# A change to a kernel

A Trainium2 kernel in raw Bass. Each change is traced through the code before it is run; then its result is given, and at the end why.

## The inputs

From the reference program:

~~~python
kernel_name = 'mk_flamingo_gated_d1_seqx_r4_7e94e8'
~~~

The reference program's inputs, by name, type and shape:

~~~text
x: float32 [4, 512, 512]
ctx_1024: float32 [4, 512, 256]
g_xattn: float32 [1]
g_ffn: float32 [1]
L0_xattn_Wq: float32 [128, 256]
L0_xattn_bq: float32 [128]
L0_xattn_Wk: float32 [128, 256]
L0_xattn_bk: float32 [128]
L0_ffn_gate_w: float32 [1408, 512]
L0_ffn_up_w: float32 [1408, 512]
L0_ffn_down_w: float32 [512, 1408]
L0_ffn_gate_s: float32 [1408]
L0_ffn_up_s: float32 [1408]
L0_ffn_down_s: float32 [512]
~~~

## The kernel

This version passes the check below.

~~~python
import concourse.bass as bass
from concourse import mybir
from concourse.alu_op_type import AluOpType as ALU
from contextlib import ExitStack
P = 128
B, S, C, D, F = 4, 512, 256, 128, 1408
T = S // P
CT = C // P
NU = F // P
NP = 3 * T
EPS = 1e-5
HI, LO = 0, 1
Q, K = 0, 1
GATE, UP, DOWN = 0, 1, 2
W3 = 3
WARM_UP = 10
DMA = 16
EVENTS = [("unit", 1), ("unit", 2), ("unit", 3), ("unit", 4), ("unit", 5), ("turn", (0, 1)),
          ("unit", 6), ("turn", (2,)), ("unit", 7), ("turn", (3,)), ("unit", 8), ("unit", 9), ("unit", 10),
          ("unit", NU)]
LAST_EVENTS = [e for e in EVENTS if e[0] == "unit" and e[1] < NU]
NE = len(EVENTS)
NTURN = sum(e[0] == "turn" for e in EVENTS)
STATS_AFTER, NORM_AFTER = 2, 4
def flamingo_kernel(nc, x, xT, ctxT, wqk, bqk, gates, w3, scales, down_s, out):
    f32, f32r, i32 = mybir.dt.float32, mybir.dt.float32r, mybir.dt.int32
    ACT = mybir.ActivationFunctionType
    AX = mybir.AxisListType
    ds = bass.ds
    x_rows = x.rearrange("b (t p) n -> b p t n", p=P)
    out_rows = out.rearrange("b (t p) n -> b p t n", p=P)
    xT_rows = xT.rearrange("b (k p) l -> b p k l", p=P)
    ctxT_rows = ctxT.rearrange("b (c p) s -> b p c s", p=P)
    with ExitStack() as stack:
        def sb(name, shape, dt=f32):
            return stack.enter_context(nc.sbuf_tensor(name, shape, dt))
        def sem(name):
            return stack.enter_context(nc.semaphore(name))
        X = sb("X", [P, B * T, S])
        Whi = sb("Whi", [P, W3, T * F], f32r)
        wraw = sb("wraw", [P, W3, F])
        actT = sb("actT", [P, 2, 2, T, S], f32r)
        mixT = sb("mixT", [P, 2, T, S], f32r)
        work = sb("work", [P, T, S])
        xraw = sb("xraw", [P, T, S])
        craw = sb("craw", [P, CT, S])
        csp = sb("csp", [P, 2, CT, S], f32r)
        qks = sb("qks", [P, 2, 2, S], f32r)
        wqs = sb("wqs", [P, 2, 2, CT, D], f32r)
        dsb = sb("dsb", [P, S])
        ident = sb("ident", [P, P])
        ones = sb("ones", [P, 1])
        half = sb("half", [P, T])
        zero = sb("zero", [P, 1])
        start = sb("start", [P, 2])
        epst = sb("epst", [P, T])
        bias = sb("bias", [P, 2])
        g2 = sb("g2", [P, 2])
        tg = sb("tg", [P, 2])
        usc = sb("usc", [P, 2, NU])
        st = sb("st", [P, T, 6])
        mv = sb("mv", [P, T, 2])
        ve = sb("ve", [P, T])
        rs = sb("rs", [P, T])
        ms = sb("ms", [P, T])
        s1 = sb("s1", [P, B * T])
        nb = sb("nb", [P, B * T])
        nmax = sb("nmax", [P, T])
        rsum = sb("rsum", [P, T])
        rinv = sb("rinv", [P, T])
        odd = sb("odd", [P, NP])
        oddp = sb("oddp", [P, 1])
        flag = sb("flag", [1, 1], i32)
        wqraw = work[:, 0, :]
        hid = work[:, 2:4, :]
        scaled = [work[:, 0, :], work[:, 1, :], wraw[:, 0, F - S:F], wraw[:, 1, F - S:F]]
        Whi_flat = Whi[:, :, :].rearrange("p m f -> p (m f)")
        wlo_gu = csp[:, :, :, :].rearrange("p a c s -> p (a c s)")
        wlo_dn = qks[:, :, :, :].rearrange("p a c s -> p (a c s)")
        actf = actT[:, :, :, :, :].rearrange("p e a k s -> p (e a k s)")
        Xf = X[:, :, :].rearrange("p t n -> p (t n)")
        def fl(ap):
            return ap.bitcast(f32)
        sc = stack.enter_context(nc.psum_tensor("sc", [P, T, S], f32))
        slot = stack.enter_context(nc.psum_tensor("slot", [P, 2, 2, S], f32))
        ctx_in, wqk_in, small_in, xt_in, x_in, const_in = (sem(n) for n in (
            "ctx_in", "wqk_in", "small_in", "xt_in", "x_in", "const_in"))
        w_in = [sem(f"w_in{n}") for n in range(W3)]
        ident_set, ident_ready = sem("ident_set"), sem("ident_ready")
        wqk_hi, wqk_lo, ctx_hi, ctx_lo = sem("wqk_hi"), sem("wqk_lo"), sem("ctx_hi"), sem("ctx_lo")
        proj_done, qk_hi, qk_lo = sem("proj_done"), sem("qk_hi"), sem("qk_lo")
        score_done, max_ready, exp_done, inv_ready, attn_ready = (sem(n) for n in (
            "score_done", "max_ready", "exp_done", "inv_ready", "attn_ready"))
        turned, turned_hi, turned_lo = sem("turned"), sem("turned_hi"), sem("turned_lo")
        xt_hi, xt_lo = sem("xt_hi"), sem("xt_lo")
        stats_raw, stats_ready, pool_step, scale_ready, tanh_ready = (sem(n) for n in (
            "stats_raw", "stats_ready", "pool_step", "scale_ready", "tanh_ready"))
        xt_scaled, const_set = sem("xt_scaled"), sem("const_set")
        x1_added, mix_scaled, shifted, mix_done, mix_free = sem("x1_added"), sem("mix_scaled"), sem("shifted"), sem("mix_done"), sem("mix_free")
        w_hi, w_checked, odd_summed, odd_total, flag_ready, dsb_ready = (sem(n) for n in (
            "w_hi", "w_checked", "odd_summed", "odd_total", "flag_ready", "dsb_ready"))
        stats2_raw, stats2_ready, rstd2_ready, normed = (sem(n) for n in (
            "stats2_raw", "stats2_ready", "rstd2_ready", "normed"))
        slot_ready, slot_free, silu_done, hid_hi, hid_lo, down_done = (sem(n) for n in (
            "slot_ready", "slot_free", "silu_done", "hid_hi", "hid_lo", "down_done"))
        out_free, bank_done, y_ready, y_last, y_out = (sem(n) for n in ("out_free", "bank_done", "y_ready", "y_last", "y_out"))
        raw_in, wlo_gu_ready, wlo_dn_ready = sem("raw_in"), sem("wlo_gu_ready"), sem("wlo_dn_ready")
        block = stack.enter_context(nc.Block())
        def by_weights(eng, program):
            eng.wait_ge(flag_ready, 1)
            some = eng.value_load(flag[0:1, 0:1], min_val=0, max_val=1)
            with eng.If(some > 0):
                program(True)
            with eng.Else():
                program(False)
        def events(b, last):
            for j, (kind, what) in enumerate(LAST_EVENTS if last else EVENTS):
                yield kind, what, b * NE + 1 + j, (1 + j) % 2
        @block.sync
        def _(sp):
            def load_piece(j, n):
                sp.dma_start(wraw[:, n, :], w3[ds(W3 * j + n, 1)].rearrange("o p f -> (o p) f")).then_inc(w_in[n], DMA)
            sp.dma_start(wqraw.rearrange("p (m c d) -> p m c d", m=2, c=CT),
                         wqk.rearrange("m (c p) d -> p m c d", p=P)).then_inc(wqk_in, DMA)
            sp.dma_start(craw[:, :, :], ctxT_rows[0]).then_inc(ctx_in, DMA)
            sp.dma_start(bias[:, :], bqk).then_inc(small_in, DMA)
            sp.dma_start(g2[:, :], gates.partition_broadcast(P)).then_inc(small_in, DMA)
            def load_context(b):
                sp.wait_ge(ctx_lo, b)
                sp.dma_start(craw[:, :, :], ctxT_rows[ds(b, 1)].rearrange("o p c s -> (o p) c s")).then_inc(ctx_in, DMA)
            def load_x(b):
                sp.wait_ge(x_in, b * DMA)
                sp.dma_start(Xf[:, ds(b * (T * S), T * S)].rearrange("p (t n) -> p t n", n=S),
                             x_rows[ds(b, 1)].rearrange("o p t n -> (o p) t n")).then_inc(x_in, DMA)
            def loads(b, more):
                if more:
                    load_context(b + 2)
                sp.wait_ge(xt_lo, (b + 1) * T)
                sp.dma_start(xraw[:, :, :], xT_rows[ds(b + 1, 1)].rearrange("o p k l -> (o p) k l")).then_inc(xt_in, DMA)
                for n in range(W3):
                    sp.wait_ge(w_checked, b * W3 + n + 1)
                    load_piece(b + 1, n)
                    if n == 0 and more:
                        load_x(b + 2)
            sp.dma_start(xraw[:, :, :], xT_rows[0]).then_inc(xt_in, DMA)
            load_context(1)
            sp.dma_start(X[:, 0:T, :], x_rows[0]).then_inc(x_in, DMA)
            load_piece(0, 0)
            sp.dma_start(usc[:, :, :].rearrange("p a u -> p (a u)"), scales).then_inc(const_in, DMA)
            sp.dma_start(dsb[:, :], down_s.partition_broadcast(P)).then_inc(const_in, DMA)
            load_piece(0, 1)
            load_piece(0, 2)
            load_x(1)
            with sp.Fori(0, B - 2) as b:
                loads(b, True)
            loads(B - 2, False)
            def phase_b(general):
                def raw_weights(b, i):
                    u, c = b * NU + i, (i % NU) * P
                    if not isinstance(b, int) or u > 0:
                        sp.wait_ge(wlo_dn_ready, u)
                    for m in (GATE, UP):
                        sp.dma_start(wraw[:, m, 0:T * P].rearrange("p (k c) -> p k c", c=P),
                                     w3[m * T:(m + 1) * T, :, c:c + P].rearrange("k p c -> p k c")).then_inc(raw_in, DMA)
                    for q in range(T):
                        at = (i % NU) * S + q * P
                        sp.dma_start(wraw[:, DOWN, q * P:(q + 1) * P],
                                     w3[DOWN * T + at // F, :, at % F:at % F + P]).then_inc(raw_in, DMA)
                def batch(b, last):
                    if general:
                        for kind, i, _, _ in events(b, last):
                            if kind == "unit":
                                raw_weights(b, i)
                    if not last:
                        sp.wait_ge(y_ready, (b + 1) * T)
                        sp.dma_start(out_rows[ds(b, 1)].rearrange("o p t n -> (o p) t n"),
                                     Xf[:, ds(b * (T * S), T * S)].rearrange("p (t n) -> p t n", n=S)).then_inc(y_out, DMA)
                    else:
                        for t, done, count in ((0, y_ready, b * T + 1), (1, y_last, 1), (2, y_ready, b * T + 2), (3, y_last, 2)):
                            sp.wait_ge(done, count)
                            sp.dma_start(out_rows[b][:, t, :], X[:, b * T + t, :]).then_inc(y_out, DMA)
                if general:
                    raw_weights(0, 0)
                with sp.Fori(0, B - 1) as b:
                    batch(b, False)
                batch(B - 1, True)
                sp.wait_ge(y_out, (B - 1 + T) * DMA)
            by_weights(sp, phase_b)
        @block.tensor
        def _(pe):
            MM = nc.tensor.matmul
            def project(b):
                pe.wait_ge(ctx_hi, b + 1)
                for m in (Q, K):
                    steps = [(wp, cp, c) for wp, cp in ((HI, HI), (LO, HI), (HI, LO)) for c in range(CT)]
                    for n, (wp, cp, c) in enumerate(steps):
                        if m == Q and n == 2 * CT:
                            pe.wait_ge(ctx_lo, b + 1)
                        last = MM(slot[:, 0, m, :], wqs[:, wp, m, c, :], csp[:, cp, c, :],
                                  start=(n == 0), stop=(n == len(steps) - 1))
                    last.then_inc(proj_done, 1)
            def scores(b):
                pe.wait_ge(qk_hi, 2 * b + 2)
                for t in range(T):
                    MM(sc[:, t, :], qks[:, HI, Q, t * P:(t + 1) * P], qks[:, HI, K, :], start=True, stop=False)
                pe.wait_ge(qk_lo, 2 * b + 2)
                for t in range(T):
                    MM(sc[:, t, :], qks[:, LO, Q, t * P:(t + 1) * P], qks[:, HI, K, :], start=False, stop=False)
                    MM(sc[:, t, :], qks[:, HI, Q, t * P:(t + 1) * P], qks[:, LO, K, :],
                       start=False, stop=True).then_inc(score_done, 1)
            def turn(bank, src, k):
                for t in range(T):
                    last = nc.tensor.transpose(bank[:, t * P:(t + 1) * P], src[:, t, k * P:(k + 1) * P], ident[:, :])
                return last
            def turn_attention(b):
                pe.wait_ge(attn_ready, (b + 1) * T)
                for k in range(T):
                    last = turn(sc[:, k, :], work, k)
                    if k % 2:
                        last.then_inc(turned, 1)
            def mix(b, t):
                if not isinstance(b, int) or b < B - 1 or t < 2:
                    pe.wait_ge(mix_free, b * T + t + 1)
                else:
                    pe.wait_ge(mix_scaled, t - 1)
                pe.wait_ge(xt_lo, b * T + t + 1)
                steps = ([(k, xp, HI) for k in range(T) for xp in (HI, LO)] + [(k, HI, LO) for k in range(T)])
                for n, (k, xp, ap) in enumerate(steps):
                    if t == 0 and k % 2 == 0 and xp == HI:
                        pe.wait_ge((turned_hi, turned_lo)[ap], 2 * b + k // 2 + 1)
                    last = MM(slot[:, 1, t % 2, :], actT[:, 0, xp, k, t * P:(t + 1) * P], mixT[:, ap, k, :],
                              start=(n == 0), stop=(n == len(steps) - 1))
                last.then_inc(mix_done, 1)
            pe.wait_ge(ident_ready, 2)
            for n in range(WARM_UP):
                MM(sc[:, 0, 0:P], ident[:, :], ident[:, :], start=True, stop=True)
            pe.wait_ge(wqk_lo, 1)
            project(0)
            scores(0)
            project(1)
            def attend(b, projected):
                turn_attention(b)
                if not projected:
                    project(b + 1)
                mix(b, 0)
                scores(b + 1)
                for t in range(1, T):
                    mix(b, t)
            attend(0, True)
            with pe.Fori(1, B - 1) as b:
                attend(b, False)
            turn_attention(B - 1)
            mix(B - 1, 0)
            mix(B - 1, 1)
            mix(B - 1, 2)
            pe.wait_ge(normed, T)
            for k in range(T):
                last = turn(sc[:, k, :], xraw, k)
                if k % 2:
                    last.then_inc(turned, 1)
            mix(B - 1, 3)
            def gate_up_first(m, k, ap):
                MM(slot[:, 0, m, :], Whi[:, m, k * F:k * F + P], actT[:, 1, ap, k, :], start=(k == 0 and ap == HI), stop=False)
            for k in range(T):
                if k % 2 == 0:
                    pe.wait_ge(turned_hi, 2 * B + k // 2 + 1)
                gate_up_first(GATE, k, HI)
            pe.wait_ge(mix_scaled, 3)
            pe.wait_ge(odd_summed, 1)
            MM(slot[0:1, 1, 0, 0:1], oddp[:, 0:1], ones[:, 0:1], start=True, stop=True).then_inc(odd_total, 1)
            for k in range(T):
                gate_up_first(UP, k, HI)
            pe.wait_ge(out_free, 2)
            for k in (0, 1):
                for m in (GATE, UP):
                    gate_up_first(m, k, LO)
            def phase_b(general):
                parts = ((HI, HI), (HI, LO), (LO, HI))[:3 if general else 2]
                def gate_up(b, i, s, first=False):
                    c, buf = (i % NU) * P, (b + 1 + i // NU) % 2
                    if general:
                        pe.wait_ge(wlo_gu_ready, b * NU + i + 1)
                    steps = [(m, k, n) for m in (GATE, UP) for k in range(T) for n in range(len(parts))]
                    if first:
                        pe.wait_ge(out_free, T)
                        steps = [(m, k, n) for m, k, n in steps if n == 2 or (n == 1 and k >= 2)]
                    for m, k, n in steps:
                        wp, ap = parts[n]
                        w = Whi[:, m, k * F + c:k * F + c + P] if wp == HI else wlo_gu[:, (m * T + k) * P:(m * T + k + 1) * P]
                        last = MM(slot[:, s, m, :], w, actf[:, ds(buf * (2 * T * S) + (ap * T + k) * S, S)],
                                  start=(k == 0 and n == 0), stop=(k == T - 1 and n == len(parts) - 1))
                    last.then_inc(slot_ready, 1)
                def down_step(b, i, t, n):
                    wp, hp = parts[n]
                    w = Whi[:, DOWN, i * S:(i + 1) * S] if wp == HI else wlo_dn[:, 0:S]
                    step = MM(sc[:, t, :], mixT[:, hp, i % T, t * P:(t + 1) * P], w,
                              start=(i == 0 and n == 0), stop=(i == NU - 1 and n == len(parts) - 1))
                    if i == NU - 1 and n == len(parts) - 1:
                        step.then_inc(bank_done, 1)
                    return step
                def down(b, i):
                    pe.wait_ge(hid_lo, b * NU + i + 1)
                    if general:
                        pe.wait_ge(wlo_dn_ready, b * NU + i + 1)
                    for t in range(T):
                        if i == 0:
                            pe.wait_ge(out_free, b * T + t + 1)
                        for n in range(len(parts)):
                            last = down_step(b, i, t, n)
                    if i < NU - 1:
                        last.then_inc(down_done, 1)
                def downs_after(i, late):
                    if not late or i < NU - 3:
                        return [i - 1]
                    return {NU - 3: [], NU - 2: [], NU - 1: [NU - 4, NU - 3]}[i]
                def last_downs(b):
                    pe.wait_ge(hid_lo, (b + 1) * NU)
                    for t in range(T):
                        for i in (NU - 2, NU - 1):
                            for n in range(len(parts)):
                                down_step(b, i, t, n)
                def batch(b, last):
                    for kind, what, e, s in events(b, last):
                        pe.wait_ge(slot_free, e + 1)
                        if kind == "unit":
                            gate_up(b, what, s)
                            for i in downs_after(what, last and not general):
                                down(b, i)
                        else:
                            for n, k in enumerate(what):
                                if k == 0:
                                    pe.wait_ge(normed, (b + 2) * T)
                                turned_now = turn(slot[:, s, n, :], xraw, k)
                            turned_now.then_inc(slot_ready, 1)
                    if last and general:
                        down(b, NU - 1)
                    elif last:
                        last_downs(b)
                gate_up(0, 0, 0, first=True)
                pe.wait_ge(mix_scaled, T)
                with pe.Fori(0, B - 1) as b:
                    batch(b, False)
                batch(B - 1, True)
            by_weights(pe, phase_b)
        @block.scalar
        def _(act):
            A = nc.scalar.activation
            def context_hi(b):
                act.wait_ge(ctx_in, (b + 1) * DMA)
                if not isinstance(b, int) or b > 0:
                    act.wait_ge(proj_done, 2 * b)
                A(csp[:, HI, :, :], craw[:, :, :], ACT.Copy).then_inc(ctx_hi, 1)
            def project_hi(b):
                for m in (Q, K):
                    act.wait_ge(proj_done, 2 * b + m + 1)
                    A(qks[:, HI, m, :], slot[:, 0, m, :], ACT.Identity, bias=bias[:, m:m + 1]).then_inc(qk_hi, 1)
            def exp(b):
                for t in range(T):
                    act.wait_ge(max_ready, b * T + t + 1)
                    A(work[:, t, :], sc[:, t, :], ACT.Exp, bias=nmax[:, t:t + 1],
                      accum_out=rsum[:, t:t + 1]).then_inc(exp_done, 1)
            def softmax(b):
                exp(b)
                for t in range(T):
                    act.wait_ge(inv_ready, 2 * b + t // 2 + 1)
                    A(work[:, t, :], work[:, t, :], ACT.Copy, scale=rinv[:, t:t + 1]).then_inc(attn_ready, 1)
            def turned_hi_half(b, h, dst):
                act.wait_ge(turned, 2 * b + h + 1)
                A(dst[:, 2 * h:2 * h + 2, :], sc[:, 2 * h:2 * h + 2, :], ACT.Copy).then_inc(turned_hi, 1)
            def shift(b, tiles):
                act.wait_ge(scale_ready, b + 1)
                for t in tiles:
                    row = Xf[:, ds(b * (T * S) + t * S, S)]
                    A(row, row, ACT.Identity, bias=nb[:, ds(b * T + t, 1)]).then_inc(shifted, 1)
            def weights_hi(j, n):
                act.wait_ge(w_in[n], (j + 1) * DMA)
                A(Whi_flat[:, ds((j * W3 + n) * F, F)], wraw[:, n, :], ACT.Copy).then_inc(w_hi, 1)
            act.wait_ge(wqk_in, DMA)
            A(wqs[:, HI, :, :, :].rearrange("p m c d -> p (m c d)"), wqraw, ACT.Copy).then_inc(wqk_hi, 1)
            context_hi(0)
            act.wait_ge(small_in, 2 * DMA)
            A(tg[:, :], g2[:, :], ACT.Tanh).then_inc(tanh_ready, 1)
            project_hi(0)
            context_hi(1)
            exp(0)
            weights_hi(0, 0)
            def attend(b, more):
                for h in range(2):
                    turned_hi_half(b, h, mixT[:, HI])
                project_hi(b + 1)
                shift(b, (0, 1))
                weights_hi(b, 1)
                shift(b, (2, 3))
                if more:
                    context_hi(b + 2)
                softmax(b + 1)
                weights_hi(b, 2)
                if more:
                    weights_hi(b + 1, 0)
            with act.Fori(0, B - 2) as b:
                attend(b, True)
            attend(B - 2, False)
            def scaled_mix(t):
                act.wait_ge(mix_done, (B - 1) * T + t + 1)
                A(work[:, t, :], slot[:, 1, t % 2, :], ACT.Identity, bias=nb[:, (B - 1) * T + t:(B - 1) * T + t + 1],
                  scale=s1[:, (B - 1) * T + t:(B - 1) * T + t + 1]).then_inc(mix_scaled, 1)
            for h in range(2):
                turned_hi_half(B - 1, h, mixT[:, HI])
            weights_hi(B - 1, 0)
            weights_hi(B - 1, 1)
            act.wait_ge(scale_ready, B)
            scaled_mix(0)
            weights_hi(B - 1, 2)
            scaled_mix(1)
            scaled_mix(2)
            for h in range(2):
                turned_hi_half(B, h, actT[:, 1, HI])
            scaled_mix(3)
            def phase_b(general):
                def unit(b, i, e, s):
                    act.wait_ge(slot_ready, e + 1)
                    A(craw[:, s, :], slot[:, s, GATE, :], ACT.Silu, scale=usc[:, GATE, i % NU:i % NU + 1]).then_inc(silu_done, 1)
                    act.wait_ge(slot_free, e + 3)
                    A(mixT[:, HI, (i % NU) % T, :], hid[:, s, :], ACT.Copy).then_inc(hid_hi, 1)
                def batch(b, last):
                    for kind, what, e, s in events(b, last):
                        if kind == "unit":
                            unit(b, what, e, s)
                        else:
                            act.wait_ge(slot_ready, e + 1)
                            A(actf[:, ds((b % 2) * (2 * T * S) + (HI * T + what[0]) * S, len(what) * S)],
                              slot[:, s, 0:len(what), :].rearrange("p k s -> p (k s)"), ACT.Copy).then_inc(turned_hi, 1)
                unit(0, 0, 0, 0)
                with act.Fori(0, B - 1) as b:
                    batch(b, False)
                batch(B - 1, True)
            by_weights(act, phase_b)
        @block.vector
        def _(dve):
            V = nc.vector
            def project_lo(b):
                for m in (Q, K):
                    dve.wait_ge(qk_hi, 2 * b + m + 1)
                    V.scalar_tensor_tensor(out=qks[:, LO, m, :], in0=slot[:, 0, m, :], scalar=bias[:, m:m + 1],
                                           in1=fl(qks[:, HI, m, :]), op0=ALU.add, op1=ALU.subtract).then_inc(qk_lo, 1)
            def row_stats(b, tiles, raw):
                for t in tiles:
                    V.bn_stats(st[:, t, :], Xf[:, ds(b * (T * S) + t * S, S)]).then_inc(raw, 1)
            def mean_variance(ready):
                for t in range(T):
                    last = V.bn_aggr(mv[:, t, :], st[:, t, :])
                last.then_inc(ready, 1)
            def softmax_max(b, n):
                for t in range(0, T, n):
                    dve.wait_ge(score_done, b * T + t + n)
                    V.tensor_reduce(nmax[:, t:t + n], sc[:, t:t + n, :], AX.X, ALU.max, negate=True).then_inc(max_ready, n)
            def inverse_sums(b, h):
                dve.wait_ge(exp_done, b * T + 2 * h + 2)
                V.reciprocal(rinv[:, 2 * h:2 * h + 2], rsum[:, 2 * h:2 * h + 2]).then_inc(inv_ready, 1)
            def turned_lo_half(b, h, dst, done, n):
                dve.wait_ge(turned_hi, 2 * b + h + 1)
                V.tensor_tensor(dst[:, LO, 2 * h:2 * h + 2, :], sc[:, 2 * h:2 * h + 2, :],
                                fl(dst[:, HI, 2 * h:2 * h + 2, :]), ALU.subtract).then_inc(done, n)
            def x1(b, t):
                dve.wait_ge(mix_done, b * T + t + 1)
                dve.wait_ge(shifted, b * T + t + 1)
                row = Xf[:, ds(b * (T * S) + t * S, S)]
                V.scalar_tensor_tensor(out=row, in0=slot[:, 1, t % 2, :], scalar=s1[:, ds(b * T + t, 1)],
                                       in1=row, op0=ALU.mult, op1=ALU.add).then_inc(mix_free, 1)
            def weights_check(j, n):
                dve.wait_ge(w_hi, j * W3 + n + 1)
                V.scalar_tensor_tensor(out=wraw[:, n, :], in0=wraw[:, n, :], scalar=1.0,
                                       in1=fl(Whi_flat[:, ds((j * W3 + n) * F, F)]), op0=ALU.mult, op1=ALU.not_equal,
                                       accum_out=odd[:, ds(j * W3 + n, 1)]).then_inc(w_checked, 1)
            def norm(b):
                dve.wait_ge(rstd2_ready, b + 1)
                for t in range(T):
                    V.tensor_scalar(xraw[:, t, :], Xf[:, ds(b * (T * S) + t * S, S)], mv[:, t, 0:1], rs[:, t:t + 1],
                                    ALU.subtract, ALU.mult).then_inc(normed, 1)
            dve.wait_ge(wqk_hi, 1)
            V.tensor_tensor(wqs[:, LO, :, :, :].rearrange("p m c d -> p (m c d)"), wqraw,
                            fl(wqs[:, HI, :, :, :].rearrange("p m c d -> p (m c d)")), ALU.subtract).then_inc(wqk_lo, 1)
            dve.wait_ge(ctx_hi, 1)
            V.tensor_tensor(csp[:, LO, :, :], craw[:, :, :], fl(csp[:, HI, :, :]), ALU.subtract).then_inc(ctx_lo, 1)
            project_lo(0)
            softmax_max(0, 1)
            for h in range(2):
                inverse_sums(0, h)
                dve.wait_ge(inv_ready, h + 1)
                for t in (2 * h, 2 * h + 1):
                    V.tensor_scalar(work[:, t, :], work[:, t, :], rinv[:, t:t + 1], None, ALU.mult).then_inc(attn_ready, 1)
            dve.wait_ge(x_in, DMA)
            row_stats(0, range(T), stats_raw)
            dve.wait_ge(stats_raw, T)
            mean_variance(stats_ready)
            def attend(b):
                for h in range(2):
                    turned_lo_half(b, h, mixT, turned_lo, 1)
                project_lo(b + 1)
                weights_check(b, 0)
                dve.wait_ge(x_in, (b + 2) * DMA)
                dve.wait_ge(scale_ready, b + 1)
                row_stats(b + 1, (0,), stats_raw)
                x1(b, 0)
                row_stats(b + 1, (1,), stats_raw)
                softmax_max(b + 1, 2)
                row_stats(b + 1, (2, 3), stats_raw)
                inverse_sums(b + 1, 0)
                dve.wait_ge(stats_raw, (b + 2) * T)
                x1(b, 1)
                inverse_sums(b + 1, 1)
                mean_variance(stats_ready)
                weights_check(b, 1)
                x1(b, 2)
                weights_check(b, 2)
                x1(b, 3)
            with dve.Fori(0, B - 1) as b:
                attend(b)
            for h in range(2):
                turned_lo_half(B - 1, h, mixT, turned_lo, 1)
            dve.wait_ge(scale_ready, B)
            row_stats(0, range(T), stats2_raw)
            dve.wait_ge(stats2_raw, T)
            mean_variance(stats2_ready)
            weights_check(B - 1, 0)
            dve.wait_ge(xt_lo, B * T)
            norm(0)
            weights_check(B - 1, 1)
            turned_lo_half(B, 0, actT[:, 1], out_free, 2)
            weights_check(B - 1, 2)
            dve.wait_ge(w_checked, NP)
            V.reduce_sum(oddp[:, :], odd[:, :], AX.X).then_inc(odd_summed, 1)
            dve.wait_ge(odd_total, 1)
            V.tensor_scalar(flag[:, :], slot[0:1, 1, 0, 0:1], 0.0, None, ALU.is_gt).then_inc(flag_ready, 1)
            turned_lo_half(B, 1, actT[:, 1], out_free, 2)
            dve.wait_ge(const_in, 2 * DMA)
            V.tensor_scalar(dsb[:, :], dsb[:, :], tg[:, 1:2], None, ALU.mult).then_inc(dsb_ready, 1)
            def phase_b(general):
                def unit(b, i, e, s):
                    if not (isinstance(b, int) and b == 0 and i == 0):
                        dve.wait_ge(hid_lo, b * NU + i)
                    dve.wait_ge(silu_done, b * NU + i + 1)
                    V.scalar_tensor_tensor(out=hid[:, s, :], in0=slot[:, s, UP, :], scalar=usc[:, UP, i % NU:i % NU + 1],
                                           in1=craw[:, s, :], op0=ALU.mult, op1=ALU.mult).then_inc(slot_free, 1)
                    dve.wait_ge(hid_hi, b * NU + i + 1)
                    V.tensor_tensor(mixT[:, LO, (i % NU) % T, :], hid[:, s, :], fl(mixT[:, HI, (i % NU) % T, :]),
                                    ALU.subtract).then_inc(hid_lo, 1)
                def batch(b, last):
                    turns = 0
                    for kind, what, e, s in events(b, last):
                        if kind == "unit":
                            if what == STATS_AFTER + 1 and not last:
                                dve.wait_ge(stats2_raw, (b + 2) * T)
                            unit(b, what, e, s)
                            if what == STATS_AFTER and not last:
                                row_stats(b + 1, range(T), stats2_raw)
                            if what == STATS_AFTER + 1 and not last:
                                mean_variance(stats2_ready)
                            if what == NORM_AFTER and not last:
                                norm(b + 1)
                        else:
                            turns += 1
                            dve.wait_ge(turned_hi, 2 * (B + 1) + b * NTURN + turns)
                            at, n = (b % 2) * (2 * T * S), len(what) * S
                            V.tensor_tensor(actf[:, ds(at + (LO * T + what[0]) * S, n)],
                                            slot[:, s, 0:len(what), :].rearrange("p k s -> p (k s)"),
                                            fl(actf[:, ds(at + (HI * T + what[0]) * S, n)]), ALU.subtract).then_inc(slot_free, 1)
                    if not last:
                        for t in range(T):
                            dve.wait_ge(bank_done, b * T + t + 1)
                            V.tensor_tensor(scaled[t], sc[:, t, :], dsb[:, :], ALU.mult).then_inc(out_free, 1)
                    else:
                        dve.wait_ge(y_ready, b * T)
                        for t in range(T):
                            dve.wait_ge(bank_done, b * T + t + 1)
                            V.tensor_tensor(scaled[t], sc[:, t, :], dsb[:, :], ALU.mult).then_inc(out_free, 1)
                            if t % 2:
                                dve.wait_ge(out_free, (b + 1) * T + t + 1)
                                V.tensor_tensor(X[:, b * T + t, :], X[:, b * T + t, :], scaled[t], ALU.add).then_inc(y_last, 1)
                dve.wait_ge(x1_added, T)
                unit(0, 0, 0, 0)
                dve.wait_ge(dsb_ready, 1)
                with dve.Fori(0, B - 1) as b:
                    batch(b, False)
                batch(B - 1, True)
            by_weights(dve, phase_b)
        @block.gpsimd
        def _(pool):
            G = nc.gpsimd
            G.memset(half[:, :], -0.5)
            G.memset(zero[:, :], 0.0).then_inc(const_set, 1)
            G.memset(epst[:, :], EPS).then_inc(const_set, 1)
            G.memset(ones[:, :], 1.0).then_inc(ident_ready, 1)
            G.memset(start[:, 0:1], 0.0).then_inc(mix_free, 2)
            G.memset(start[:, 1:2], 0.0).then_inc(slot_free, 2)
            G.memset(ident[:, :], 1.0).then_inc(ident_set, 1)
            pool.wait_ge(ident_set, 1)
            G.affine_select(out=ident[:, :], in_=ident[:, :], compare_op=ALU.is_equal, fill=0.0, base=0,
                            pattern=[[-1, P]], channel_multiplier=1).then_inc(ident_ready, 1)
            def split_x(b, t):
                cols = slice(t * P, (t + 1) * P)
                G.tensor_tensor(actT[:, 0, HI, :, cols], xraw[:, :, cols],
                                zero[:, 0:1].unsqueeze(1).to_broadcast([P, T, P]), ALU.add).then_inc(xt_hi, 1)
                pool.wait_ge(xt_hi, b * T + t + 1)
                G.tensor_tensor(actT[:, 0, LO, :, cols], xraw[:, :, cols], fl(actT[:, 0, HI, :, cols]),
                                ALU.subtract).then_inc(xt_lo, 1)
            def context_lo(b):
                pool.wait_ge(ctx_hi, b + 1)
                G.tensor_tensor(csp[:, LO, :, :], craw[:, :, :], fl(csp[:, HI, :, :]), ALU.subtract).then_inc(ctx_lo, 1)
            def rstd(step):
                G.tensor_tensor(ve[:, :], mv[:, :, 1], epst[:, :], ALU.add).then_inc(pool_step, 1)
                pool.wait_ge(pool_step, step)
                return G.tensor_tensor(rs[:, :], ve[:, :], half[:, :], ALU.pow)
            def scale_x(b):
                pool.wait_ge(stats_ready, b + 1)
                rstd(2 * b + 1).then_inc(pool_step, 1)
                G.tensor_scalar(ms[:, :], mv[:, :, 0], -1.0, None, ALU.mult)
                pool.wait_ge(pool_step, 2 * b + 2)
                G.tensor_tensor(s1[:, ds(b * T, T)], rs[:, :], tg[:, 0:1].to_broadcast([P, T]), ALU.mult).then_inc(xt_scaled, 1)
                pool.wait_ge(xt_scaled, b + 1)
                G.tensor_tensor(nb[:, ds(b * T, T)], ms[:, :], s1[:, ds(b * T, T)], ALU.mult).then_inc(scale_ready, 1)
            pool.wait_ge(const_set, 2)
            pool.wait_ge(xt_in, DMA)
            split_x(0, 0)
            split_x(0, 1)
            context_lo(1)
            split_x(0, 2)
            split_x(0, 3)
            pool.wait_ge(tanh_ready, 1)
            scale_x(0)
            def attend(b, more2):
                pool.wait_ge(xt_in, (b + 2) * DMA)
                for t in range(T):
                    pool.wait_ge(mix_done, b * T + t + 1)
                    split_x(b + 1, t)
                    if t == 0:
                        if more2:
                            context_lo(b + 2)
                        scale_x(b + 1)
            with pool.Fori(0, B - 2) as b:
                attend(b, True)
            attend(B - 2, False)
            def rstd2(b):
                pool.wait_ge(stats2_ready, b + 1)
                rstd(2 * B + b + 1).then_inc(rstd2_ready, 1)
            rstd2(0)
            for t in range(T):
                pool.wait_ge(mix_scaled, t + 1)
                row = X[:, (B - 1) * T + t, :]
                G.tensor_tensor(row, row, work[:, t, :], ALU.add).then_inc(x1_added, 1)
            def phase_b(general):
                def low_weights(b, i):
                    u, c = b * NU + i, (i % NU) * P
                    pool.wait_ge(raw_in, (u + 1) * (2 + T) * DMA)
                    if not isinstance(b, int) or u > 0:
                        pool.wait_ge(silu_done, u)
                    for m in (GATE, UP):
                        last = G.tensor_tensor(wlo_gu[:, m * T * P:(m + 1) * T * P].rearrange("p (k c) -> p k c", c=P),
                                               wraw[:, m, 0:T * P].rearrange("p (k c) -> p k c", c=P),
                                               fl(Whi[:, m, :]).rearrange("p (k f) -> p k f", f=F)[:, :, c:c + P], ALU.subtract)
                    last.then_inc(wlo_gu_ready, 1)
                    if i == NU:
                        pool.wait_ge(bank_done, (b + 1) * T)
                    elif i > 0:
                        pool.wait_ge(down_done, b * (NU - 1) + i)
                    G.tensor_tensor(wlo_dn[:, 0:S], wraw[:, DOWN, 0:S], fl(Whi[:, DOWN, (i % NU) * S:(i % NU + 1) * S]),
                                    ALU.subtract).then_inc(wlo_dn_ready, 1)
                def batch(b, last):
                    for kind, what, e, s in events(b, last):
                        if kind == "unit":
                            if general:
                                low_weights(b, what)
                            if what == STATS_AFTER + 2 and not last:
                                rstd2(b + 1)
                    for t in (0, 2) if last else range(T):
                        pool.wait_ge(out_free, (b + 1) * T + t + 1)
                        row = Xf[:, ds(b * (T * S) + t * S, S)]
                        G.tensor_tensor(row, row, scaled[t], ALU.add).then_inc(y_ready, 1)
                if general:
                    low_weights(0, 0)
                with pool.Fori(0, B - 1) as b:
                    batch(b, False)
                batch(B - 1, True)
            by_weights(pool, phase_b)
def kernel(**inputs):
    import numpy as np
    import concourse.bacc as bacc
    from concourse.bass_utils import run_bass_kernel_spmd
    a = {k: np.asarray(v) for k, v in inputs.items()}
    def rows(w, tiles):
        return w.reshape(tiles, P, -1).transpose(1, 0, 2).reshape(P, -1)
    arrays = {
        "x": a["x"],
        "xT": a["x"].transpose(0, 2, 1),
        "ctxT": a["ctx_1024"].transpose(0, 2, 1),
        "wqk": np.stack([a["L0_xattn_Wq"].T, a["L0_xattn_Wk"].T]),
        "bqk": np.stack([a["L0_xattn_bq"], a["L0_xattn_bk"]], axis=1),
        "gates": np.concatenate([a["g_xattn"], a["g_ffn"]]),
        "w3": np.concatenate([rows(a[f"L0_ffn_{w}_w"].T, n).reshape(P, T, F).transpose(1, 0, 2)
                              for w, n in (("gate", T), ("up", T), ("down", NU))]),
        "scales": np.concatenate([a["L0_ffn_gate_s"].reshape(NU, P).T, a["L0_ffn_up_s"].reshape(NU, P).T], axis=1),
        "down_s": a["L0_ffn_down_s"],
    }
    arrays = {k: np.ascontiguousarray(v) for k, v in arrays.items()}
    nc = bacc.Bacc("TRN2", target_bir_lowering=False, num_devices=1)
    args = [nc.dram_tensor(k, v.shape, mybir.dt.from_np(v.dtype), kind="ExternalInput").ap() for k, v in arrays.items()]
    out = nc.dram_tensor("out", (B, S, S), mybir.dt.float32, kind="ExternalOutput").ap()
    flamingo_kernel(nc, *args, out)
    return run_bass_kernel_spmd(nc, [arrays], core_ids=[0]).results[0]["out"]
~~~

## The check

Each version is built for the chip and then run in the instruction-level simulator with its race detector on. The run must end, and the outputs must be finite and agree with the reference within bounds. A version can fail by a data race, a semaphore race, a deadlock, NaN or inf, wrong values, a read of memory that it has not written, or a refusal by the build. The simulator fills memory that was never written with NaN and refuses most reads of bytes that still belong to an earlier tile.

## Change 1, to the kernel above

~~~diff
--- before.py
+++ after.py
@@ -36,6 +36,8 @@
             return stack.enter_context(nc.sbuf_tensor(name, shape, dt))
         def sem(name):
             return stack.enter_context(nc.semaphore(name))
+        def fl(ap):
+            return ap.bitcast(f32)
         X = sb("X", [P, B * T, S])
         Whi = sb("Whi", [P, W3, T * F], f32r)
         wraw = sb("wraw", [P, W3, F])
@@ -48,6 +50,7 @@
         qks = sb("qks", [P, 2, 2, S], f32r)
         wqs = sb("wqs", [P, 2, 2, CT, D], f32r)
         dsb = sb("dsb", [P, S])
+        mx = sb("mx", [P, S])
         ident = sb("ident", [P, P])
         ones = sb("ones", [P, 1])
         half = sb("half", [P, T])
@@ -60,27 +63,25 @@
         usc = sb("usc", [P, 2, NU])
         st = sb("st", [P, T, 6])
         mv = sb("mv", [P, T, 2])
-        ve = sb("ve", [P, T])
+        vm = sb("vm", [P, 2, T])
+        ve, ms = vm[:, 0, :], vm[:, 1, :]
         rs = sb("rs", [P, T])
-        ms = sb("ms", [P, T])
         s1 = sb("s1", [P, B * T])
         nb = sb("nb", [P, B * T])
-        nmax = sb("nmax", [P, T])
-        rsum = sb("rsum", [P, T])
-        rinv = sb("rinv", [P, T])
-        odd = sb("odd", [P, NP])
-        oddp = sb("oddp", [P, 1])
+        softmax_small = sb("softmax_small", [P, 3, T])
+        nmax, rsum, rinv = (softmax_small[:, n, :] for n in range(3))
+        odds = sb("odds", [P, NP + 1])
+        odd, oddp = odds[:, 0:NP], odds[:, NP:NP + 1]
         flag = sb("flag", [1, 1], i32)
         wqraw = work[:, 0, :]
         hid = work[:, 2:4, :]
         scaled = [work[:, 0, :], work[:, 1, :], wraw[:, 0, F - S:F], wraw[:, 1, F - S:F]]
+        mixed = [dsb, mx]
         Whi_flat = Whi[:, :, :].rearrange("p m f -> p (m f)")
         wlo_gu = csp[:, :, :, :].rearrange("p a c s -> p (a c s)")
         wlo_dn = qks[:, :, :, :].rearrange("p a c s -> p (a c s)")
         actf = actT[:, :, :, :, :].rearrange("p e a k s -> p (e a k s)")
         Xf = X[:, :, :].rearrange("p t n -> p (t n)")
-        def fl(ap):
-            return ap.bitcast(f32)
         sc = stack.enter_context(nc.psum_tensor("sc", [P, T, S], f32))
         slot = stack.enter_context(nc.psum_tensor("slot", [P, 2, 2, S], f32))
         ctx_in, wqk_in, small_in, xt_in, x_in, const_in = (sem(n) for n in (
@@ -147,13 +148,14 @@
             sp.dma_start(X[:, 0:T, :], x_rows[0]).then_inc(x_in, DMA)
             load_piece(0, 0)
             sp.dma_start(usc[:, :, :].rearrange("p a u -> p (a u)"), scales).then_inc(const_in, DMA)
-            sp.dma_start(dsb[:, :], down_s.partition_broadcast(P)).then_inc(const_in, DMA)
             load_piece(0, 1)
             load_piece(0, 2)
             load_x(1)
             with sp.Fori(0, B - 2) as b:
                 loads(b, True)
             loads(B - 2, False)
+            sp.wait_ge(x1_added, 2 * (B - 1))
+            sp.dma_start(dsb[:, :], down_s.partition_broadcast(P)).then_inc(const_in, DMA)
             def phase_b(general):
                 def raw_weights(b, i):
                     u, c = b * NU + i, (i % NU) * P
@@ -219,10 +221,12 @@
                     if k % 2:
                         last.then_inc(turned, 1)
             def mix(b, t):
-                if not isinstance(b, int) or b < B - 1 or t < 2:
-                    pe.wait_ge(mix_free, b * T + t + 1)
+                if t < 2:
+                    pe.wait_ge(mix_scaled, 2 * b + t + 1)
+                elif not isinstance(b, int) or b < B - 1:
+                    pe.wait_ge(mix_free, 2 * b + t - 1)
                 else:
-                    pe.wait_ge(mix_scaled, t - 1)
+                    pe.wait_ge(mix_scaled, 2 * B + t - 1)
                 pe.wait_ge(xt_lo, b * T + t + 1)
                 steps = ([(k, xp, HI) for k in range(T) for xp in (HI, LO)] + [(k, HI, LO) for k in range(T)])
                 for n, (k, xp, ap) in enumerate(steps):
@@ -265,7 +269,7 @@
                 if k % 2 == 0:
                     pe.wait_ge(turned_hi, 2 * B + k // 2 + 1)
                 gate_up_first(GATE, k, HI)
-            pe.wait_ge(mix_scaled, 3)
+            pe.wait_ge(mix_scaled, 2 * B + 3)
             pe.wait_ge(odd_summed, 1)
             MM(slot[0:1, 1, 0, 0:1], oddp[:, 0:1], ones[:, 0:1], start=True, stop=True).then_inc(odd_total, 1)
             for k in range(T):
@@ -337,7 +341,7 @@
                     elif last:
                         last_downs(b)
                 gate_up(0, 0, 0, first=True)
-                pe.wait_ge(mix_scaled, T)
+                pe.wait_ge(mix_scaled, 2 * B + T)
                 with pe.Fori(0, B - 1) as b:
                     batch(b, False)
                 batch(B - 1, True)
@@ -361,17 +365,26 @@
                       accum_out=rsum[:, t:t + 1]).then_inc(exp_done, 1)
             def softmax(b):
                 exp(b)
-                for t in range(T):
+                for t in range(T - 1):
                     act.wait_ge(inv_ready, 2 * b + t // 2 + 1)
                     A(work[:, t, :], work[:, t, :], ACT.Copy, scale=rinv[:, t:t + 1]).then_inc(attn_ready, 1)
             def turned_hi_half(b, h, dst):
                 act.wait_ge(turned, 2 * b + h + 1)
                 A(dst[:, 2 * h:2 * h + 2, :], sc[:, 2 * h:2 * h + 2, :], ACT.Copy).then_inc(turned_hi, 1)
-            def shift(b, tiles):
+            def shift(b):
                 act.wait_ge(scale_ready, b + 1)
-                for t in tiles:
+                for t in (0, 1):
                     row = Xf[:, ds(b * (T * S) + t * S, S)]
                     A(row, row, ACT.Identity, bias=nb[:, ds(b * T + t, 1)]).then_inc(shifted, 1)
+            def scaled_mix(b, t):
+                act.wait_ge(mix_done, b * T + t + 1)
+                if isinstance(b, int):
+                    act.wait_ge(scale_ready, b + 1)
+                elif t == 2:
+                    act.wait_ge(x1_added, (b + 1) * 2)
+                to = work[:, t, :] if isinstance(b, int) and b == B - 1 else mixed[t - 2][:, :]
+                A(to, slot[:, 1, t % 2, :], ACT.Identity, bias=nb[:, ds(b * T + t, 1)],
+                  scale=s1[:, ds(b * T + t, 1)]).then_inc(mix_scaled, 1)
             def weights_hi(j, n):
                 act.wait_ge(w_in[n], (j + 1) * DMA)
                 A(Whi_flat[:, ds((j * W3 + n) * F, F)], wraw[:, n, :], ACT.Copy).then_inc(w_hi, 1)
@@ -388,34 +401,30 @@
                 for h in range(2):
                     turned_hi_half(b, h, mixT[:, HI])
                 project_hi(b + 1)
-                shift(b, (0, 1))
+                shift(b)
                 weights_hi(b, 1)
-                shift(b, (2, 3))
                 if more:
                     context_hi(b + 2)
                 softmax(b + 1)
                 weights_hi(b, 2)
+                scaled_mix(b, 2)
                 if more:
                     weights_hi(b + 1, 0)
+                scaled_mix(b, 3)
             with act.Fori(0, B - 2) as b:
                 attend(b, True)
             attend(B - 2, False)
-            def scaled_mix(t):
-                act.wait_ge(mix_done, (B - 1) * T + t + 1)
-                A(work[:, t, :], slot[:, 1, t % 2, :], ACT.Identity, bias=nb[:, (B - 1) * T + t:(B - 1) * T + t + 1],
-                  scale=s1[:, (B - 1) * T + t:(B - 1) * T + t + 1]).then_inc(mix_scaled, 1)
             for h in range(2):
                 turned_hi_half(B - 1, h, mixT[:, HI])
             weights_hi(B - 1, 0)
             weights_hi(B - 1, 1)
-            act.wait_ge(scale_ready, B)
-            scaled_mix(0)
+            scaled_mix(B - 1, 0)
             weights_hi(B - 1, 2)
-            scaled_mix(1)
-            scaled_mix(2)
+            scaled_mix(B - 1, 1)
+            scaled_mix(B - 1, 2)
             for h in range(2):
                 turned_hi_half(B, h, actT[:, 1, HI])
-            scaled_mix(3)
+            scaled_mix(B - 1, 3)
             def phase_b(general):
                 def unit(b, i, e, s):
                     act.wait_ge(slot_ready, e + 1)
@@ -457,13 +466,16 @@
             def inverse_sums(b, h):
                 dve.wait_ge(exp_done, b * T + 2 * h + 2)
                 V.reciprocal(rinv[:, 2 * h:2 * h + 2], rsum[:, 2 * h:2 * h + 2]).then_inc(inv_ready, 1)
+            def over_sum(b, t):
+                dve.wait_ge(inv_ready, 2 * b + t // 2 + 1)
+                V.tensor_scalar(work[:, t, :], work[:, t, :], rinv[:, t:t + 1], None, ALU.mult).then_inc(attn_ready, 1)
             def turned_lo_half(b, h, dst, done, n):
                 dve.wait_ge(turned_hi, 2 * b + h + 1)
                 V.tensor_tensor(dst[:, LO, 2 * h:2 * h + 2, :], sc[:, 2 * h:2 * h + 2, :],
                                 fl(dst[:, HI, 2 * h:2 * h + 2, :]), ALU.subtract).then_inc(done, n)
             def x1(b, t):
                 dve.wait_ge(mix_done, b * T + t + 1)
-                dve.wait_ge(shifted, b * T + t + 1)
+                dve.wait_ge(shifted, b * 2 + t + 1)
                 row = Xf[:, ds(b * (T * S) + t * S, S)]
                 V.scalar_tensor_tensor(out=row, in0=slot[:, 1, t % 2, :], scalar=s1[:, ds(b * T + t, 1)],
                                        in1=row, op0=ALU.mult, op1=ALU.add).then_inc(mix_free, 1)
@@ -486,9 +498,8 @@
             softmax_max(0, 1)
             for h in range(2):
                 inverse_sums(0, h)
-                dve.wait_ge(inv_ready, h + 1)
                 for t in (2 * h, 2 * h + 1):
-                    V.tensor_scalar(work[:, t, :], work[:, t, :], rinv[:, t:t + 1], None, ALU.mult).then_inc(attn_ready, 1)
+                    over_sum(0, t)
             dve.wait_ge(x_in, DMA)
             row_stats(0, range(T), stats_raw)
             dve.wait_ge(stats_raw, T)
@@ -510,10 +521,9 @@
                 x1(b, 1)
                 inverse_sums(b + 1, 1)
                 mean_variance(stats_ready)
+                over_sum(b + 1, T - 1)
                 weights_check(b, 1)
-                x1(b, 2)
                 weights_check(b, 2)
-                x1(b, 3)
             with dve.Fori(0, B - 1) as b:
                 attend(b)
             for h in range(2):
@@ -577,7 +587,7 @@
                             if t % 2:
                                 dve.wait_ge(out_free, (b + 1) * T + t + 1)
                                 V.tensor_tensor(X[:, b * T + t, :], X[:, b * T + t, :], scaled[t], ALU.add).then_inc(y_last, 1)
-                dve.wait_ge(x1_added, T)
+                dve.wait_ge(x1_added, 2 * B + 2)
                 unit(0, 0, 0, 0)
                 dve.wait_ge(dsb_ready, 1)
                 with dve.Fori(0, B - 1) as b:
@@ -591,7 +601,7 @@
             G.memset(zero[:, :], 0.0).then_inc(const_set, 1)
             G.memset(epst[:, :], EPS).then_inc(const_set, 1)
             G.memset(ones[:, :], 1.0).then_inc(ident_ready, 1)
-            G.memset(start[:, 0:1], 0.0).then_inc(mix_free, 2)
+            G.memset(start[:, 0:1], 0.0).then_inc(mix_scaled, 2)
             G.memset(start[:, 1:2], 0.0).then_inc(slot_free, 2)
             G.memset(ident[:, :], 1.0).then_inc(ident_set, 1)
             pool.wait_ge(ident_set, 1)
@@ -622,12 +632,17 @@
             pool.wait_ge(const_set, 2)
             pool.wait_ge(xt_in, DMA)
             split_x(0, 0)
+            context_lo(1)
             split_x(0, 1)
-            context_lo(1)
             split_x(0, 2)
             split_x(0, 3)
             pool.wait_ge(tanh_ready, 1)
             scale_x(0)
+            def add_mixed(b, t):
+                last = isinstance(b, int) and b == B - 1
+                pool.wait_ge(mix_scaled, 2 + 2 * b + (t + 1 if last else t - 1))
+                row = Xf[:, ds(b * (T * S) + t * S, S)]
+                G.tensor_tensor(row, row, work[:, t, :] if last else mixed[t - 2][:, :], ALU.add).then_inc(x1_added, 1)
             def attend(b, more2):
                 pool.wait_ge(xt_in, (b + 2) * DMA)
                 for t in range(T):
@@ -637,6 +652,8 @@
                         if more2:
                             context_lo(b + 2)
                         scale_x(b + 1)
+                for t in (2, 3):
+                    add_mixed(b, t)
             with pool.Fori(0, B - 2) as b:
                 attend(b, True)
             attend(B - 2, False)
@@ -645,9 +662,7 @@
                 rstd(2 * B + b + 1).then_inc(rstd2_ready, 1)
             rstd2(0)
             for t in range(T):
-                pool.wait_ge(mix_scaled, t + 1)
-                row = X[:, (B - 1) * T + t, :]
-                G.tensor_tensor(row, row, work[:, t, :], ALU.add).then_inc(x1_added, 1)
+                add_mixed(B - 1, t)
             def phase_b(general):
                 def low_weights(b, i):
                     u, c = b * NU + i, (i % NU) * P
~~~

### Trace

1. The hunks in order.
- `fl` is defined earlier; `mx` [P, S] is added.
- `ve`/`ms`, `nmax`/`rsum`/`rinv` and `odd`/`oddp` become slices of merged buffers; `mixed = [dsb, mx]`.
- SP: the `dsb` load moves behind `x1_added >= 2 * (B - 1)`.
- PE: the waits of `mix(b, t)` are renumbered over `mix_scaled` and `mix_free`; two later `mix_scaled` thresholds become `2 * B + 3` and `2 * B + T`.
- ACT: `softmax` leaves tile 3; `shift` covers tiles 0 and 1; `scaled_mix(b, t)` runs for tiles 2 and 3 of every batch and waits on `x1_added` or `scale_ready`.
- DVE: `over_sum` is new; `x1` keeps tiles 0 and 1; `x1_added` is awaited at `2 * B + 2`.
- Pool: the first `start` memset now raises `mix_scaled` by 2; `context_lo(1)` moves up; `add_mixed` is new.

2. Space, in bytes per partition. Large buffers: X 32768, Whi 67584, wraw 16896, actT 32768, mixT 16384, work 8192, xraw 8192, craw 4096, csp 8192, qks 8192, wqs 4096, dsb 2048, mx 2048, ident 512. They sum to 211968. The small ones sum to 568 raw, or 832 if each is rounded to 32 bytes. That gives 212536 or 212800 against about 208 KiB = 212992, the usable figure the Trainium skill's SBUF page gives. It fits, narrowly; the builder's exact rounding is not printed.

3. Merged buffers. `nmax`, `rsum`, `rinv`, `ve`, `ms`, `odd` and `oddp` keep their names as [P, n] slices, so `nmax[:, t:t + 1]` and `oddp[:, 0:1]` still resolve to the bytes their writers fill. Slices of one buffer are disjoint. No suspicion remains.

4. PE waits against `mix_scaled`. The memset gives 2, so `mix(0, 0)` (>= 1) and `mix(0, 1)` (>= 2) pass. `mix(0, 2)` needs `mix_free >= 1`, given by `x1(0, 0)`; `mix(0, 3)` needs 2. `mix(1, 0)` needs `mix_scaled >= 3`, which is the count after `scaled_mix(0, 2)`, the reader of bank `slot[:, 1, 0, :]`. For b = 3, t = 2 the threshold is 9: 2 + 6 + 1. The thresholds 11 and 12 also match. The numbering is consistent if every `scaled_mix` runs.

5. Moved `context_lo(1)`. It waits `ctx_hi >= 2`, from `context_hi(1)`, which ACT issues after `ctx_in` 32 and `proj_done >= 2`. SP loads that context after `ctx_lo >= 1`, raised by DVE. None of these needs `split_x(0, 1)`, so the pool is not trapped there.

6. Softmax handover. In batch 1, ACT raises `attn_ready` three times and DVE once in `over_sum(b + 1, T - 1)`, which waits `inv_ready >= 2 * 1 + 1 + 1 = 4`, the count after `inverse_sums(1, 1)`. That one waits `exp_done`, so `work[:, 3, :]` is written. PE waits for 8 in total, so both engines' increments are required. It closes there.

7. ACT's `scaled_mix` on the first loop trip. Does the wait have an increment that can come before it? The line is
`elif t == 2: act.wait_ge(x1_added, (b + 1) * 2)`.
`act.Fori(0, B - 2)` gives a register value of 0 on the first trip, so `isinstance(b, int)` is false and the second arm applies. `scaled_mix(0, 2)` therefore waits for `x1_added >= 2`.

8. Who raises `x1_added`? Only `add_mixed`, ending in `.then_inc(x1_added, 1)`. No memset primes it; the two `start` memsets raise `mix_scaled` and `slot_free`. The first calls are in pool `attend(0)`: `add_mixed(0, 2)` waits
`pool.wait_ge(mix_scaled, 2 + 2 * b + (t + 1 if last else t - 1))`,
which for b = 0, t = 2 is 2 + 0 + 1 = 3. For t = 3 it is 4.

9. Who raises `mix_scaled` from 2 to 3? Only the activation in `scaled_mix`, whose first instance is exactly `scaled_mix(0, 2)`. So ACT holds at `x1_added >= 2` with the value 0, and the pool holds at `mix_scaled >= 3` with the value 2. Each waits for the other. Both waits sit in the engines' own program order, so no schedule avoids them. Reaching `x1_added = 2` even needs `scaled_mix(0, 3)`, which follows on the same stalled ACT queue.

10. Do the others halt too? PE passes `turn_attention(1)` (`attn_ready` 8) and `project(2)`, then waits in `mix(1, 0)` for `mix_scaled >= 3`. DVE finishes `weights_check(0, 2)` and waits in `turned_lo_half(1, 0, ...)` for `turned_hi >= 3`, which the stalled ACT would raise. SP waits on `xt_lo` or later counts. Everything stops in the first batches.

11. Could a race be met before the stall? `x1(0, 0)` and `x1(0, 1)` wait `shifted` 1 and 2, and `shift(0)` raises exactly two. `mix(0, 2)` and `mix(0, 3)` wait on `mix_free` for the banks those read. `project(2)` writes `slot[:, 0]` after `scores(1)` waited `qk_lo >= 4`. No unordered pair appears this early.

12. Remaining places. `scaled_mix(B - 2, 2)` takes the `int` arm and waits only `scale_ready >= 3`, which the pool raises in `attend(1)` before `add_mixed(1, 2)`. So the overwrite of `dsb` there could race with that pool read. It lies beyond the stall. The `dsb` load at `x1_added >= 6` and DVE's threshold of 10 (6 + 4) agree with the totals.

13. Forecast. The circular wait of steps 7 to 9 is certain on every schedule and comes before the possible race of step 12; space fits by the sum in step 2. The build should finish and the simulated run should stop with ACT and the pool waiting on each other in batch 0.

Verdict before the run: it deadlocks (chance of passing: 3 in 100).

### Result

The version deadlocked.

~~~text
DeadlockException: Deadlock detected!
simulate(): machine quiescent with 6 timeline(s) still parked — deadlock:
  Core 0: ACT waits for PL, PL waits for ACT.
  The program has branches, so an instruction said to be still to come may never run.
  Core 0: ACT is stuck at I-4633 (FusedRegOps, just before kernel.py:386): x1_added (Sem135) is 0 and must be >= 2. PL I-4123 (TensorTensor, kernel.py:645) would add 1, but comes 1 instruction after I-4689, where PL is stuck; 7 more instructions would add to it.
  Core 0: PL is stuck at I-4689 (FusedRegOps, just before kernel.py:645): mix_scaled (Sem136) is 2 and must be >= 3. ACT I-2804 (Activation, kernel.py:386) would add 1, but comes 1 instruction after I-4633, where ACT is stuck; 7 more instructions would add to it.
  Core 0: PE is stuck at I-4581 (FusedRegOps, just before kernel.py:235): mix_scaled (Sem136) is 2 and must be >= 3. ACT I-2804 (Activation, kernel.py:386) would add 1, but comes 1 instruction after I-4633, where ACT is stuck; 7 more instructions would add to it.
  Core 0: DVE is stuck at I-3264 (TensorTensor, kernel.py:474): turned_hi (Sem124) is 2 and must be >= 3. ACT I-2689 (Activation, kernel.py:373) adds 1 on each pass of its loop, and ACT is stuck in that loop at I-4633; 13 more instructions would add to it.
  Core 0: SP is stuck at I-4569 (FusedRegOps, just before kernel.py:123): w_checked (Sem141) is 3 and must be >= 4. DVE I-3290 (TensorScalarPtr, kernel.py:484) adds 1 on each pass of its loop, and DVE is stuck in that loop at I-3264; 5 more instructions would add to it.
~~~

## Trying a fix

Steps 7 to 9 found this: ACT needs `x1_added` >= 2 at 0, PL needs `mix_scaled` >= 3 at 2. Buffer reuse needs only earlier batches' adds, count `2 * b`. Step 12's slip in the `int` arm for batch `B - 2` is mended too, with count 4.

~~~diff
--- before.py
+++ after.py
@@ -379,8 +379,8 @@
             def scaled_mix(b, t):
                 act.wait_ge(mix_done, b * T + t + 1)
-                if isinstance(b, int):
+                if isinstance(b, int) and b == B - 1:
                     act.wait_ge(scale_ready, b + 1)
                 elif t == 2:
-                    act.wait_ge(x1_added, (b + 1) * 2)
+                    act.wait_ge(x1_added, b * 2)
                 to = work[:, t, :] if isinstance(b, int) and b == B - 1 else mixed[t - 2][:, :]
                 A(to, slot[:, 1, t % 2, :], ACT.Identity, bias=nb[:, ds(b * T + t, 1)],
~~~

Batch 0 now waits for 0, batch 1 for 2 and batch 2 for 4, all supplied by earlier pool batches. One wait at tile 2 protects both `mixed` buffers, and `shift(b)` already waited for the scales. Pool increments above each count need the activations behind the wait. The totals 6, 10 and 12 still agree, and no space is added. The remaining risk is a later fault hidden by the stall. Chance of passing: 88 in 100.

The patched version passed the check.

The run confirms that the cycle is gone and that all batches finish within the bounds; the patched version was not run on a chip. The patch cures the fault: each batch that writes `mixed` waits for the earlier batches' adds, the order that reuse of `mixed` needs. It gives up no part of the change. The count of 4 for batch `B - 2` was not tested alone, so no run shows the need of the changed `if` line.

## Why change 1 failed

The rule that decides the case comes from the code: an increment that sits behind a wait cannot satisfy it. A wait for a free buffer must cover the reads of the old contents, here the earlier batches' adds, and must not need the adds that consume the new ones.

Before the change DVE's `x1` updated tiles 2 and 3 in place from PSUM, so in the looped batches ACT handed Pool no scaled mix tile to add.

The waits depend on no timing, so a chip would hang as well (not run).

The trace in hindsight. The decision came in steps 7 to 9, and the parked engines of step 10 match the message; for SP the step left the count open ("`xt_lo` or later counts"), and it is `w_checked`.

One detail is false. Step 12 says `scaled_mix(B - 2, 2)` "waits only `scale_ready >= 3`". It first waits `mix_done >= 2 * 4 + 3 = 11`. That does not close the doubt: `mix(2, 2)` needs `xt_lo >= 11`, which Pool raises in `attend(1)`, still ahead of `add_mixed(1, 2)`.

The race named there was not run, since the stall comes first. The patched version does not have it: the call with b = 2 waits `x1_added >= 4`, which batch 1's adds complete.

Step 2 left the rounding open at 212800 bytes of about 208 KiB; the build did finish.

To carry over. When a change adds a buffer handed from one engine to another, check that the writer's wait for a free buffer covers the reads of the old contents and needs none of the new ones, and run the first trip with the starting semaphore values. Check too that a batch outside the loop, called with a Python int, keeps that wait where it writes the same buffer.
